# A change to a kernel

A Trainium2 kernel in raw Bass. Each change is traced through the code before it is run; then its result is given, and at the end why.

## The inputs

From the reference program:

~~~python
kernel_name = 'mk_audio_tower_d1_tok_audfeat768_r4_da238d'
~~~

The reference program's inputs, by name, type and shape:

~~~text
x: float32 [64, 256, 192]
L0_tok_W_w: float32 [192, 192]
L0_tok_W_b: float32 [192]
L0_tok_b: float32 [192]
L0_tok_V_w: float32 [1, 192]
L0_tok_V_b: float32 [1]
L0_tok_P_w: float32 [192, 192]
L0_tok_P_b: float32 [192]
L0_attn_basis_w: float32 [64, 192]
L0_attn_core: float32 [64, 64]
L0_attn_head_residual: float32 [12, 64, 64]
L0_attn_value_w: float32 [192, 192]
L0_attn_value_b: float32 [192]
L0_ffn_gate_weight: float32 [8, 192]
L0_ffn_gate_bias: float32 [8]
L0_ffn_w1: float32 [8, 128, 192]
L0_ffn_w2: float32 [8, 192, 128]
L0_ffn_w3: float32 [8, 128, 192]
L0_ffn_sw1: float32 [128, 192]
L0_ffn_sw2: float32 [192, 128]
L0_ffn_sw3: float32 [128, 192]
~~~

## The kernel

This version passes the check below. Parts that the changes do not touch are left out, as marked.

~~~python
import numpy as np
import concourse.bass as bass
from concourse import mybir
from contextlib import ExitStack
F32 = mybir.dt.float32
F16 = mybir.dt.float16
I32 = mybir.dt.int32
ALU = mybir.AluOpType
ACT = mybir.ActivationFunctionType
AX = mybir.AxisListType
B, S, D = 64, 256, 192
PL, STRIDE = 4, 2
P = (S - PL) // STRIDE + 1
NH, R = 12, 64
HD = D // NH
HV = HD + 1
U = 4
NU = NH // U
UW = U * P
NP = NH // 2
QW = NP * P
E, TOPK, G = 8, 2, 4
I = 128
NE = E + 1
CUT = D + 1 - 128
SHIFT = 2.0 ** 15
TB = 4
NG = B // TB
LAST = B + 14
# ... lines 30 to 36 stand in the diff
FFN_MAX, FFN_ROW, FFN_TOP, FFN_ALL, FFN_SCALES = 14, 17, 17, 20, 20
EARLY = (E, 0)
HI_SPLITS = {21 + m: (("w2", "w3", "w1")[m // 2], EARLY[m % 2]) for m in range(6)}
LO_SPLITS = {23: ("w2", E, 0), 24: ("w2", 0, 0)}
LO_SPLITS.update({25 + m: (("w3", "w1")[m // 4], EARLY[m // 2 % 2], m % 2) for m in range(8)})
OVERWRITES = {18: (2, 2), 27: (4, 6), 45: (6, 10)}
HI_TILES = {4: "w3", 6: "w1", 8: "w2"}
LO_TILES = {7: ("w3", 0), 8: ("w3", 1), 9: ("w1", 0), 10: ("w1", 1), 11: ("w2", 0)}
def tile_of(n):
    return (n, E) if n < NG else ((n - NG) % NG, (n - NG) // NG)
def next_expert(n):
    e = (n - NG) // NG + 1
    return e if n >= NG and e < E else None
def his(e):
    return 6 + 3 * e
def los(e):
    return 10 + 5 * e
# ... lines 54 to 58 left out
    for it in range(LAST):
# ... lines 60 to 62 left out
def audio_tower(nc, x, x_t, w_tok, b_tok, v_tok, vb_tok, p_tok, attn_w, attn_vb, core, head_res,
                gate_w, gate_b, w1, w3, w2, eye, out):
    with ExitStack() as ctx:
# ... lines 66 to 77 left out
        eye_s = sb("eye_s", [128, 128])
        eye16 = sb("eye16", [128, 128], F16)
        AW = 128 + D
        attn_hi = sb("attn_hi", [128, 3, AW], F16)
        attn_lo = sb("attn_lo", [128, 2, AW], F16)
# ... lines 83 to 89 left out
        head_hi = sb("head_hi", [128, NP, 128], F16)
        head_lo = sb("head_lo", [128, NP, 128], F16)
        stage = sb("stage", [128, 64 * 53])
        gate_raw = sb("gate_raw", [128, 3, E])
        head_raw = stage[:, 0:NH * R].rearrange("p (h s) -> p h s", h=NH)
# ... lines 95 to 97 left out
        NSC = 7
        BASIS, VALUE, GATE, HEADS, W1, W3, W2 = range(NSC)
        amax = sb("amax", [128, NSC])
# ... lines 101 to 105 left out
        amax_diag = sb("amax_diag", [4, 4])
        ones_row = sb("ones_row", [4, 128])
        power = sb("power", [128, NSC])
        inverse = sb("inverse", [128, NSC])
# ... lines 110 to 123 left out
        pooled = sb("pooled", [P, 2, D + 1])
# ... lines 125 to 145 left out
        attn_raw = q_a[:].rearrange("p a n -> p (a n)").bitcast(F32)[:, 0:3 * AW].rearrange("p (a n) -> p a n", a=3)
# ... lines 147 to 169 left out
        inner_lo = over_b[:, 4 * GW:6 * GW].rearrange("p (a n) -> p a n", a=2)
        zd = q_pair[:].rearrange("p a n -> p (a n)").rearrange("p (r n) -> p r n", r=3)
        HALF = GW // 2
        sizes = (("sig", E), ("biased", E), ("masked", E), ("rank", E), ("cmp", E),
                 ("group", G), ("group_rank", G), ("group_cmp", G), ("norm", 1))
        room, at = {}, 0
        for name, width in sizes:
            room[name] = stage[0:P, at:at + B * width].rearrange("p (b e) -> p b e", e=width)
            at += B * width
        sig, biased, masked, rank, comp = (room[n] for n in ("sig", "biased", "masked", "rank", "cmp"))
        group, group_rank, group_cmp, norm = (room[n] for n in ("group", "group_rank", "group_cmp", "norm"))
        tok_bank, pool_bank, lat_bank, turn_bank = (bank(n) for n in ("tok_b", "pool_b", "lat_b_", "turn_b"))
        q_bank, max_bank, s_bank, ctx_bank = (bank(n) for n in ("q_bank", "max_b", "s_bank", "ctx_b"))
        banks = [tok_bank, pool_bank, lat_bank, s_bank, q_bank, max_bank, ctx_bank, turn_bank]
        att_ps = turn_bank[0:P, 0:NU * 128].rearrange("p (h d) -> p h d", d=32)
        lat16 = lat_bank[:, :].bitcast(F16)
        turn16 = turn_bank[:, :].bitcast(F16)
        s = {n: sem(n) for n in (
            "tok_params", "attn_params", "head_params", "w1_params", "w3_params", "w2_params",
            "amax_part", "amaxT_psum", "amax_diag", "amax_psum", "ffn_amax", "ffn_rows", "ffn_top", "ffn_all", "prep", "consts", "tok_ready", "attn_ready", "heads_ready", "ffn_scaled",
            "ffn_hi", "ffn_lo", "expert_in0", "expert_in1", "zd_in0", "zd_in1", "zd_in2",
            "xT_in0", "xT_in1", "wins_in0", "wins_in1", "shifted0", "shifted1",
            "max_rows0", "max_rows1", "max_rows2", "spread0", "spread1", "spread2",
            "tok_psum", "pooledT_psum", "h_psum", "z1T_psum", "lat_psum",
            "val_psum", "q_psum", "max_psum", "s_psum", "ctx_psum", "maxT_psum", "att_psum",
            "z2T_psum", "logit_psum",
            "tanh_done", "win_exp", "pooledT_copied", "h_copied", "xn1", "z1T_copied", "lat_hi", "q_hi",
            "exp_done", "maxT_copied", "ctxT_copied", "xn2", "z2_hi", "z2T_copied",
            "score_done", "win_max_done", "win_z_done", "win_r_done", "stats1", "mv1", "lat_lo", "val_done",
            "q_lo", "max_done", "max_hi", "max_hl_done", "recip_done", "att_done", "res_done", "stats2", "mv2",
            "logits_copied",
            "prod_done", "half_done", "pooled_done", "vpe_done", "rstd_done", "shift1", "shift2",
            "z1_hi", "z1_done", "z2_done", "lat_copied",
            "gate_tanh", "gate_step", "ranks_started", "h1_psum", "h3_psum", "silu_done", "inner_done",
            "inner_hi_done", "inner_lo_done", "y_psum", "acc_done", "last_acc", "stored",
        )}
        block = ctx.enter_context(nc.Block())
        @block.sync
        def _(sp):
# ... lines 209 to 246 left out
            for dst, src in ((v_tok_s[:], v_tok), (vb_s[:], vb_tok), (eye_s[:], eye)):
                sp.dma_start(dst, src).then_inc(s["tok_params"], 16)
            load_frames(0)
            sp.dma_start(head_raw, head_res).then_inc(s["head_params"], 16)
            sp.dma_start(core_raw, core).then_inc(s["head_params"], 16)
            load_tokens(1)
            for dst, src in ((attn_raw, attn_w), (gate_raw[:], gate_w)):
# ... lines 254 to 258 left out
            def step(it):
# ... lines 260 to 270 left out
                if it == FFN_ROW:
                    sp.wait_ge(s["ffn_amax"], 10)
                    sp.dma_start(amax_row[:].rearrange("o (p c) -> o p c", c=3), amax[:, W1:NSC]
                                 ).then_inc(s["ffn_rows"], 16)
                if it == FFN_ALL:
                    sp.wait_ge(s["ffn_top"], 1)
                    sp.dma_start(amax_all[:, W1:NSC], amax_top_ffn[:].unsqueeze(1).to_broadcast([1, 128, 3])
                                 ).then_inc(s["ffn_all"], 16)
# ... lines 279 to 301 left out
            def store(first, count):
                for rows in (slice(0, 112), slice(112, P)):
# ... lines 304 to 325 left out
        def _(pool):
            for m, (place, value) in enumerate((
# ... lines 328 to 331 left out
                pool.memset(place, value).then_inc(s["consts"], 1)
                pool.wait_ge(s["consts"], m + 1)
            def weigh(n):
                if on(n):
                    pool.wait_ge(s["win_exp"], n + 1)
                    pool.wait_ge(s[f"wins_in{n % 2}"], 16 * (n // 2 + 1))
                    pool.tensor_tensor(wins[0:P, n % 2, :, :], wins[0:P, n % 2, :, :],
                                       win_e[:, n % 2, :].unsqueeze(2).to_broadcast([P, PL, D]),
                                       ALU.mult).then_inc(s["prod_done"], 1)
# ... lines 341 to 373 left out
            def first_shift(n):
                if on(n):
                    pool.wait_ge(s["rstd_done"], n + 1)
                    pool.tensor_scalar(shift[:, n % 2, 0:1], mv[:, n % 2, 0, 0:1], rstd[:, n % 2, 0:1], -1.0,
                                       ALU.mult, ALU.mult).then_inc(s["shift1"], 1)
            def second_shift(n):
                if LAG <= n < B + LAG:
                    pool.wait_ge(s["rstd_done"], n + 1)
                    pool.tensor_scalar(shift[:, n % 2, 1:2], mv[:, n % 2, 1, 0:1], rstd[:, n % 2, 1:2], -1.0,
                                       ALU.mult, ALU.mult).then_inc(s["shift2"], 1)
# ... lines 384 to 389 left out
            def first_lo(n):
                if on(n):
                    pool.wait_ge(s["z1_hi"], n + 1)
                    pool.tensor_tensor(z1[:, n % 2, D:2 * D], xn1[:, n % 2, :], z1[:, n % 2, 0:D],
                                       ALU.subtract).then_inc(s["z1_done"], 1)
# ... lines 395 to 398 left out
            def second_lo(n):
                if on(n):
                    pool.wait_ge(s["xn2"], n + 1)
                    pool.wait_ge(s["z2_hi"], n + 1)
                    pool.tensor_tensor(z2[:, n % 2, D:2 * D], xn2[:, n % 2, :], z2[:, n % 2, 0:D],
                                       ALU.subtract).then_inc(s["z2_done"], 1)
            def inner_los(n, half_):
                for m in range(2):
# ... lines 407 to 409 left out
                    part = slice(m * HALF, (m + 1) * HALF)
                    pool.tensor_tensor(inner_lo[:, half_, part], inner[:, half_, part], inner_hi[:, half_, part],
                                       ALU.subtract).then_inc(s["inner_lo_done"], 1)
            def step(it):
# ... lines 414 to 424 left out
                if it in HI_SPLITS:
                    name, e = HI_SPLITS[it]
                    pool.wait_ge(s["ffn_scaled"], 1)
                    if name == "w2":
                        pool.tensor_scalar(w2_hi[:, e, :], w2_raw[:, e, :], inverse[:, W2:W2 + 1], None,
                                           ALU.mult).then_inc(s["ffn_hi"], 1)
                    else:
                        c, raw, hi, lo = ffn[name]
                        cols = slice(e * I, (e + 1) * I)
                        pool.tensor_scalar(hi[:, :, cols], raw[:, :, cols], inverse[:, c:c + 1], None,
                                           ALU.mult).then_inc(s["ffn_hi"], 1)
# ... lines 436 to 447 left out
        def _(act):
# ... lines 449 to 460 left out
            def copy_pooledT(n):
                if on(n):
# ... lines 463 to 465 left out
                    act.activation(pooledT[:, n % 2, :], pool_bank[:, 0:2 * P],
                                   ACT.Copy).then_inc(s["pooledT_copied"], 1)
            def copy_h(n):
                if on(n):
                    act.wait_ge(s["h_psum"], n + 1)
                    act.wait_ge(s["win_r_done"], n + 1)
                    act.activation(res[:, n, :], pool_bank[0:P, 0:D], ACT.Copy,
                                   scale=win_r[:, n % 2, :]).then_inc(s["h_copied"], 1)
            def first_norm(n):
                if on(n):
# ... lines 476 to 478 left out
                    act.activation(xn1[:, n % 2, :], res[:, n, :], ACT.Identity, bias=shift[:, n % 2, 0:1],
                                   scale=rstd[:, n % 2, 0:1]).then_inc(s["xn1"], 1)
            def copy_z1T(n):
                if on(n):
# ... lines 483 to 486 left out
                    act.activation(z1T[:, n % 2, :, :], lat16[:, 0:384].rearrange("p (c n) -> p c n", c=3)[:, :, 0:P],
                                   ACT.Copy).then_inc(s["z1T_copied"], 1)
            def latent_low_rows(n):
                if on(n):
# ... lines 491 to 493 left out
                    act.activation(lat_d[R:128, n % 2, P:2 * P], lat_bank[R:128, 0:P], ACT.Copy)
            def latent_high_rows(n):
                if on(n):
                    act.activation(lat_d[0:R, n % 2, 0:P], lat_bank[0:R, 0:P], ACT.Copy)
            def latent_again(n):
                if on(n):
                    if n >= RING:
                        act.wait_ge(s["s_psum"], NU * (n - RING + 1))
                    act.activation(lat_a[0:R, n % RING, :], lat_bank[0:R, 0:P], ACT.Copy).then_inc(s["lat_hi"], 1)
            def query_hi(u, n):
                if on(n):
# ... lines 505 to 507 left out
                    act.activation(q_pair[:, n % 2, u * 2 * P:(u + 1) * 2 * P], q_bank[:, 0:2 * P],
                                   ACT.Copy).then_inc(s["q_hi"], 1)
            def copy_maxT(n):
                if on(n):
# ... lines 512 to 514 left out
                    act.activation(max_hlT[:, n % 2, :], lat16[0:2 * NH, 0:P], ACT.Copy).then_inc(s["maxT_copied"], 1)
            def exps(u, n):
                if on(n):
                    if u == 0 and n == 0:
                        act.wait_ge(s["heads_ready"], 1)
# ... lines 520 to 522 left out
                    act.activation(probs[:, (NU * n + u) % 4, :], s_bank[0:P, 0:UW], ACT.Exp,
                                   scale=exp_scale[0:P, :]).then_inc(s["exp_done"], 1)
            def copy_ctxT(n):
                if on(n):
# ... lines 527 to 529 left out
                    act.activation(ctxT[:, n % 2, :], ctx_bank[:, 0:NU * P], ACT.Copy).then_inc(s["ctxT_copied"], 1)
            def second_norm(n):
                if on(n):
                    act.wait_ge(s["shift2"], n + 1)
                    if n >= 2:
                        act.wait_ge(s["z2_done"], n - 1)
                    act.activation(xn2[:, n % 2, :], res[:, n, :], ACT.Identity, bias=shift[:, (n + LAG) % 2, 1:2],
                                   scale=rstd[:, (n + LAG) % 2, 1:2]).then_inc(s["xn2"], 1)
            def second_hi(n):
                if on(n):
                    act.wait_ge(s["shift2"], n + 1)
                    if n >= 2:
                        act.wait_ge(s["z2T_psum"], n - 1)
                    act.activation(z2[:, n % 2, 0:D], res[:, n, :], ACT.Identity, bias=shift[:, (n + LAG) % 2, 1:2],
                                   scale=rstd[:, (n + LAG) % 2, 1:2]).then_inc(s["z2_hi"], 1)
            def copy_z2T(n):
                if on(n):
                    act.wait_ge(s["z2T_psum"], n + 1)
                    if n in OVERWRITES:
                        act.wait_ge(s["ffn_hi"], OVERWRITES[n][0])
                        act.wait_ge(s["ffn_lo"], OVERWRITES[n][1])
                    act.activation(z2T[:, n, :, :], turn16[:, 0:384].rearrange("p (c n) -> p c n", c=3)[:, :, 0:P],
                                   ACT.Copy).then_inc(s["z2T_copied"], 1)
            def silus(n, half_):
                act.wait_ge(s["h1_psum"], n + 1)
                if n >= 2:
                    act.wait_ge(s["inner_done"], 2 * (n - 1))
                act.activation(silu[:, half_, :], banks[half_][:, 0:TB * P], ACT.Silu,
                               scale=power[:, W1:W1 + 1]).then_inc(s["silu_done"], 1)
            def inner_his(n, half_):
                for m in range(2):
                    act.wait_ge(s["inner_done"], 2 * n + m + 1)
                    if n >= 2 and m == 0:
                        act.wait_ge(s["y_psum"], n - 1)
                    part = slice(m * HALF, (m + 1) * HALF)
                    act.activation(inner_hi[:, half_, part], inner[:, half_, part],
                                   ACT.Copy).then_inc(s["inner_hi_done"], 1)
            def step(it):
                copy_ctxT(it - 11)
                query_hi(2, it - 9)
                copy_z1T(it - 8)
                exps(0, it - 10)
                second_hi(it - 12)
                latent_low_rows(it - 8)
                latent_high_rows(it - 8)
                latent_again(it - 8)
                second_norm(it - 12)
                exps(1, it - 10)
                copy_h(it - 6)
                query_hi(0, it - 8)
                copy_maxT(it - 9)
                exps(2, it - 10)
                first_norm(it - 7)
                window_exp(it - 3)
                query_hi(1, it - 8)
                tanh(it - 1)
                copy_pooledT(it - 5)
                copy_z2T(it - 13)
                part = LOADS.get(it)
                if part == "w2":
                    act.dma_start(w2_raw, w2).then_inc(s["w2_params"], 16)
                elif part == "w3":
                    act.dma_start(w3_raw, w3.rearrange("p (a n) -> p a n", a=3)).then_inc(s["w3_params"], 16)
                elif part == "w1":
                    act.dma_start(w1_raw, w1.rearrange("p (a n) -> p a n", a=3)).then_inc(s["w1_params"], 16)
                if it == B + 11:
                    silus(0, 0)
                if it == B + 12:
                    inner_his(0, 0)
                    silus(1, 1)
                if it == B + 13:
                    inner_his(1, 1)
            walk(step)
            act.wait_ge(s["logits_copied"], B)
            act.activation(logits[:], logits[:], ACT.Tanh, scale=gate_scale[0:P, :]).then_inc(s["gate_tanh"], 1)
            def expert_hi(name, e):
                if name == HI_TILES[4]:
                    act.wait_ge(s[f"expert_in{e % 2}"], 16 * 3 * ((e + 1) // 2))
                if name == "w2":
                    act.activation(w2_hi[:, e, :], again["w2"][:, e % 2, :], ACT.Copy,
                                   scale=inverse[:, W2:W2 + 1]).then_inc(s["ffn_hi"], 1)
                else:
                    c, raw, hi, lo = ffn[name]
                    act.activation(hi[:, :, e * I:(e + 1) * I], again[name][:, e % 2, :, :], ACT.Copy,
                                   scale=inverse[:, c:c + 1]).then_inc(s["ffn_hi"], 1)
# ... lines 615 to 620 left out
        def _(dve):
            prepared = [0]
            def link(ins):
                prepared[0] += 1
                ins.then_inc(s["prep"], 1)
                dve.wait_ge(s["prep"], prepared[0])
            def scale_of(c0, c1):
                link(dve.tensor_scalar(amax_all[:, c0:c1], amax_all[:, c0:c1], 2.0 ** -100, None, ALU.max))
                link(dve.tensor_scalar(power[:, c0:c1].bitcast(I32), amax_all[:, c0:c1].bitcast(I32),
                                       0x7F800000, None, ALU.bitwise_and))
                link(dve.reciprocal(inverse[:, c0:c1], power[:, c0:c1]))
            def split(hi, lo, raw, lo_raw, hi_part, c):
                link(dve.tensor_scalar(hi, raw, inverse[:, c:c + 1], None, ALU.mult))
                link(dve.scalar_tensor_tensor(lo, lo_raw, inverse[:, c:c + 1], hi_part, ALU.mult, ALU.subtract))
            link(dve.memset(ctx_bank[:, :], 0.0))
            dve.wait_ge(s["tok_params"], 16 * 5)
            link(dve.tensor_copy(eye16[:], eye_s[:]))
            dve.tensor_tensor(w_tok_s[96:128, 1, :], w_tok_s[96:128, 1, :], b_tok_s[96:128, :],
                              ALU.add).then_inc(s["tok_ready"], 1)
            def biggest(c, src, axis):
                return dve.tensor_reduce(amax[:, c:c + 1], src, axis, ALU.max, apply_absolute_value=True)
            def make_heads():
                dve.wait_ge(s["head_params"], 16 * 2)
                link(dve.tensor_reduce(head_sum, head_raw.rearrange("p h s -> p s h"), AX.X, ALU.add))
                link(dve.tensor_tensor(core_raw, core_raw, head_sum, ALU.subtract))
                link(dve.tensor_scalar(core_raw, core_raw, 1.0 / NH, None, ALU.mult))
                link(dve.tensor_tensor(head_raw, head_raw, core_raw.unsqueeze(1).to_broadcast([128, NH, R]),
                                       ALU.add))
            def measure_attn():
                dve.wait_ge(s["attn_params"], 16 * 5)
                link(biggest(BASIS, attn_raw[:, 0:2, 0:128], AX.XY))
                link(biggest(VALUE, attn_raw[:, 0:2, 128:AW], AX.XY))
                link(biggest(GATE, gate_raw[:, 0:2, :], AX.XY))
                biggest(HEADS, head_raw, AX.XY).then_inc(s["amax_part"], 1)
            def spread_amax():
                dve.wait_ge(s["amaxT_psum"], 1)
                link(dve.tensor_reduce(amax_top[:], s_bank[0:4, 0:128], AX.X, ALU.max))
                link(dve.tensor_scalar(amax_top[:], amax_top[:], 2.0 ** -100, None, ALU.max))
                link(dve.tensor_scalar(amax_top[:].bitcast(I32), amax_top[:].bitcast(I32), 0x7F800000, None,
                                       ALU.bitwise_and))
                dve.tensor_tensor(amax_diag[:], eye_s[0:4, 0:4], amax_top[:].to_broadcast([4, 4]),
                                  ALU.mult).then_inc(s["amax_diag"], 1)
            def split_attn():
                dve.wait_ge(s["amax_psum"], 1)
                link(dve.tensor_copy(power[:, 0:4], s_bank[:, 128:132]))
                link(dve.reciprocal(inverse[:, 0:4], power[:, 0:4]))
                split(attn_hi[:, :, 0:128], attn_lo[:, :, 0:128], attn_raw[:, :, 0:128],
                      attn_raw[:, 0:2, 0:128], attn_hi[:, 0:2, 0:128], BASIS)
                split(attn_hi[:, :, 128:AW], attn_lo[:, :, 128:AW], attn_raw[:, :, 128:AW],
                      attn_raw[:, 0:2, 128:AW], attn_hi[:, 0:2, 128:AW], VALUE)
                link(dve.memset(gate_hl[:, 2, 1, :], 0.0))
                split(gate_hl[:, :, 0, :], gate_hl[:, 0:2, 1, :], gate_raw[:], gate_raw[:, 0:2, :],
                      gate_hl[:, 0:2, 0, :], GATE)
                dve.tensor_scalar(gate_scale[:], power[:, GATE:GATE + 1], 0.5, None,
                                  ALU.mult).then_inc(s["attn_ready"], 1)
            def split_heads():
                pair_raw = head_raw.rearrange("p (q a) s -> p q (a s)", a=2)
                split(head_hi[:], head_lo[:], pair_raw, pair_raw, head_hi[:], HEADS)
                link(dve.tensor_tensor(exp_scale[:], power[:, BASIS:BASIS + 1], power[:, BASIS:BASIS + 1], ALU.mult))
                link(dve.tensor_tensor(exp_scale[:], exp_scale[:], power[:, HEADS:HEADS + 1], ALU.mult))
                dve.tensor_scalar(exp_scale[:], exp_scale[:], R ** -0.5, None, ALU.mult).then_inc(s["heads_ready"], 1)
            def measure(name, m):
                dve.wait_ge(s[f"{name}_params"], 16)
                if name == "w2":
                    src, c = w2_raw[:, 3 * m:3 * m + 3, :], W2
                else:
                    src, c = ffn[name][1][:, 0:2, m * FW // 9:(m + 1) * FW // 9], ffn[name][0]
                col = 3 * (c - W1) + m
                dve.tensor_reduce(amax_ffn[:, col:col + 1], src, AX.XY, ALU.max,
                                  apply_absolute_value=True).then_inc(s["ffn_amax"], 1)
            def join_amax():
                dve.wait_ge(s["ffn_amax"], 9)
                dve.tensor_reduce(amax[:, W1:NSC], amax_ffn[:].rearrange("p (k c) -> p k c", c=3), AX.X,
                                  ALU.max).then_inc(s["ffn_amax"], 1)
            def top_amax():
                dve.wait_ge(s["ffn_rows"], 16)
                dve.tensor_reduce(amax_top_ffn[:], amax_row[:].rearrange("o (p c) -> o c p", c=3), AX.X,
                                  ALU.max).then_inc(s["ffn_top"], 1)
            def scale_ffn():
                dve.wait_ge(s["ffn_all"], 16)
                scale_of(W1, NSC)
                link(dve.tensor_scalar(inner_scale[:], inverse[:, W1:W1 + 1], 0.25, None, ALU.mult))
                link(dve.tensor_tensor(down_scale[:], power[:, W1:W1 + 1], power[:, W3:W3 + 1], ALU.mult))
                link(dve.tensor_tensor(down_scale[:], down_scale[:], power[:, W2:W2 + 1], ALU.mult))
                dve.tensor_scalar(down_scale[:], down_scale[:], 4.0, None, ALU.mult).then_inc(s["ffn_scaled"], 1)
            def lo_half(name, e, half_, raw):
                c = {"w1": W1, "w3": W3, "w2": W2}[name]
                if name == "w2":
                    out_, left, hi_part, rows = w2_lo[:, e, :], raw, w2_hi[:, e, :], slice(0, 128)
                else:
                    hi, lo = ffn[name][2:4]
                    cols = slice(e * I, (e + 1) * I)
                    rows, src = ((slice(0, 128), 0) if half_ == 0 else
                                 (slice(0, R), 1) if name == "w1" else (slice(R, 128), 2))
                    out_, left, hi_part = lo[rows, half_, cols], raw[rows, src, :], hi[rows, src, cols]
                dve.scalar_tensor_tensor(out_, left, inverse[rows, c:c + 1], hi_part,
                                         ALU.mult, ALU.subtract).then_inc(s["ffn_lo"], 1)
# ... lines 718 to 722 left out
                lo_half(name, e, half_, again[name][:, e % 2])
            def score_token(c, n):
                if on(n):
                    if c == 0:
                        dve.wait_ge(s["tanh_done"], n + 1)
                        if n >= 2:
                            dve.wait_ge(s["win_exp"], n - 1)
                    ins = dve.tensor_tensor_reduce(
                        out=dot[:, c, :], in0=tok_bank[:, c * D:(c + 1) * D], in1=v_tok_s[:], scale=1.0,
                        scalar=vb_s[:, 0:1], op0=ALU.mult, op1=ALU.add, accum_out=score[:, n % 2, c:c + 1])
                    if c == 1:
                        ins.then_inc(s["score_done"], 1)
            def window_max(n):
                if on(n):
                    dve.wait_ge(s[f"shifted{n % 2}"], 16 * (n // 2 + 1))
                    dve.tensor_reduce(win_top[:, n % 2, :], score[0:P, n % 2, :], AX.X, ALU.max,
                                      negate=True).then_inc(s["win_max_done"], 1)
            def window_sum(n):
                if on(n):
                    dve.wait_ge(s["win_exp"], n + 1)
                    if n >= 2:
                        dve.wait_ge(s["pooledT_psum"], n - 1)
                    dve.tensor_reduce(pooled[:, n % 2, D:D + 1], win_e[:, n % 2, :], AX.X,
                                      ALU.add).then_inc(s["win_z_done"], 1)
            def window_recip(n):
                if on(n):
                    dve.wait_ge(s["win_z_done"], n + 1)
                    if n >= 2:
                        dve.wait_ge(s["h_copied"], n - 1)
                    dve.reciprocal(win_r[:, n % 2, :], pooled[:, n % 2, D:D + 1]).then_inc(s["win_r_done"], 1)
            def first_stats(n):
                if on(n):
                    dve.wait_ge(s["h_copied"], n + 1)
                    if n >= 1:
                        dve.wait_ge(s["mv1"], n)
                    dve.bn_stats(stats[:, 0, :], res[:, n, :]).then_inc(s["stats1"], 1)
            def first_mean(n):
                if on(n):
# ... lines 761 to 764 left out
            def latent_lo(n):
                if on(n):
                    dve.wait_ge(s["lat_hi"], n + 1)
                    dve.tensor_tensor(lat_a[R:128, n % RING, :], lat_bank[R:128, 0:P], lat_d[R:128, n % 2, P:2 * P],
                                      ALU.subtract).then_inc(s["lat_lo"], 1)
            def value_copy(n):
                if on(n):
# ... lines 772 to 774 left out
                    dve.scalar_tensor_tensor(
                        vals[:, n % 2, :, 0:HD], max_bank[0:P, 0:D].rearrange("p (h d) -> p h d", d=HD),
                        power[0:P, VALUE:VALUE + 1], value_b[0:P, :].rearrange("p (h d) -> p h d", d=HD),
                        ALU.mult, ALU.add).then_inc(s["val_done"], 1)
            def query_lo(u, n):
                if on(n):
                    dve.wait_ge(s["q_hi"], NU * n + u + 1)
                    cols = slice(u * 2 * P, (u + 1) * 2 * P)
                    dve.tensor_tensor(q_lows[:, n % 2, cols], q_bank[:, 0:2 * P], q_pair[:, n % 2, cols],
                                      ALU.subtract).then_inc(s["q_lo"], 1)
# ... lines 785 to 790 left out
            def max_hi(n):
                if on(n):
# ... lines 793 to 795 left out
                    dve.tensor_scalar(max_hl[:, n % 2, 0:NH], row_max[:, n % 2, :], -1.0 / SHIFT, None,
                                      ALU.mult).then_inc(s["max_hi"], 1)
            def max_lo(n):
                if on(n):
                    dve.wait_ge(s["max_hi"], n + 1)
                    dve.scalar_tensor_tensor(max_hl[:, n % 2, NH:2 * NH], row_max[:, n % 2, :], -1.0 / SHIFT,
                                             max_hl[:, n % 2, 0:NH], ALU.mult, ALU.subtract
                                             ).then_inc(s["max_hl_done"], 1)
            def attention_recip(n):
                if on(n):
                    dve.wait_ge(s["att_psum"], n + 1)
                    dve.reciprocal(recip[:], att_ps[:, :, HD]).then_inc(s["recip_done"], 1)
            def attention_scale(n):
                if on(n):
                    dve.wait_ge(s["recip_done"], n + 1)
                    dve.tensor_tensor(att_ps[:, :, 0:HD], att_ps[:, :, 0:HD],
                                      recip[:].unsqueeze(2).to_broadcast([P, NH, HD]),
                                      ALU.mult).then_inc(s["att_done"], 1)
# ... lines 814 to 835 left out
            def inners(n, half_):
                dve.wait_ge(s["silu_done"], n + 1)
                dve.wait_ge(s["h3_psum"], n + 1)
                for m in range(2):
                    part = slice(m * HALF, (m + 1) * HALF)
                    dve.scalar_tensor_tensor(inner[:, half_, part], banks[2 + half_][:, part], inner_scale[:],
                                             silu[:, half_, part], ALU.mult, ALU.mult).then_inc(s["inner_done"], 1)
            def accumulate(n, g, e, half_):
# ... lines 844 to 846 left out
                for b in range(TB):
# ... lines 848 to 850 left out
                    ins = dve.scalar_tensor_tensor(r, y, weight, r, ALU.mult, ALU.add)
# ... lines 852 to 855 left out
            def step(it):
# ... lines 857 to 862 left out
                second_mean(it - 11)
                value_copy(it - 9)
                first_stats(it - 6)
                window_recip(it - 4)
                query_lo(0, it - 8)
                window_max(it - 3)
                gate_logits(it - 14)
                first_mean(it - 6)
                maxima(0, it - 8)
                window_sum(it - 3)
                query_lo(1, it - 8)
                score_token(0, it - 1)
                maxima(1, it - 8)
                score_token(1, it - 1)
                query_lo(2, it - 8)
                attention_recip(it - 10)
# ... lines 879 to 886 stand in the diff
                if it == HEADS_SPLIT:
                    split_heads()
                if it in CHUNKS:
                    measure(*CHUNKS[it])
                if it == FFN_MAX:
                    join_amax()
                if it == FFN_TOP:
                    top_amax()
                if it == FFN_SCALES:
                    scale_ffn()
                if it in LO_SPLITS:
                    split_lo(*LO_SPLITS[it])
                if it == B + 11:
                    inners(0, 0)
                if it == B + 13:
                    inners(1, 1)
            walk(step)
# ... lines 904 to 908 left out
            def compare(out_, val, tmp, n, d):
                then(dve.tensor_tensor(tmp[:, :, 0:n - d], val[:, :, 0:n - d], val[:, :, d:n], ALU.is_ge))
                then(dve.tensor_tensor(out_[:, :, d:n], out_[:, :, d:n], tmp[:, :, 0:n - d], ALU.add))
                then(dve.tensor_tensor(out_[:, :, 0:n - d], out_[:, :, 0:n - d], tmp[:, :, 0:n - d], ALU.subtract))
            def of_group(values):
                return (values.rearrange("p b g -> p (b g)").unsqueeze(2).to_broadcast([P, B * G, E // G]))
            def gate_part(m):
                pair = biased.rearrange("p b (g e) -> p b g e", e=E // G)
                in_pairs = masked.rearrange("p b (g e) -> p (b g) e", e=E // G)
                if m == 0:
                    dve.wait_ge(s["gate_tanh"], 1)
                    then(dve.tensor_scalar(sig, logits[:], 0.5, 0.5, ALU.mult, ALU.add))
# ... lines 921 to 930 left out
                elif m == 4:
                    then(dve.tensor_scalar(group_cmp, group_rank, 1.5, None, ALU.is_lt))
                    then(dve.tensor_scalar(group, group_cmp, 1e30, -1e30, ALU.mult, ALU.add))
                elif m == 5:
                    then(dve.tensor_tensor(in_pairs, biased.rearrange("p b (g e) -> p (b g) e", e=E // G),
                                           of_group(group_cmp), ALU.mult))
# ... lines 937 to 939 left out
                elif m == 5 + E:
                    then(dve.scalar_tensor_tensor(masked, rank, TOPK - 0.5, sig, ALU.is_lt, ALU.mult))
                    then(dve.tensor_reduce(norm[:, :, 0], masked, AX.X, ALU.add))
                elif m == 6 + E:
                    then(dve.tensor_scalar(norm, norm, 1e-6, None, ALU.add))
                    then(dve.reciprocal(norm, norm))
                    then(dve.tensor_scalar(norm, norm, down_scale[0:P, :], None, ALU.mult))
                else:
                    then(dve.tensor_tensor(choice[:], masked, norm.to_broadcast([P, B, E]), ALU.mult))
# ... lines 949 to 963 left out
        def _(pe):
            def mm(out_, lhsT, rhs, start=True, stop=True):
                return pe.matmul(out_, lhsT, rhs, start=start, stop=stop)
            def split_product(out_, left, right):
                terms = [(0, 0), (1, 0), (2, 0), (0, 1), (1, 1)]
                for m, (tile, lo) in enumerate(terms):
# ... lines 970 to 976 left out
            def token_layer(c, n):
                if on(n):
                    if c == 0:
                        if n == 0:
                            pe.wait_ge(s["consts"], 1)
                            pe.wait_ge(s["tok_ready"], 1)
                        pe.wait_ge(s[f"xT_in{n % 2}"], 16 * (n // 2 + 1))
                        if n >= 1:
                            pe.wait_ge(s["score_done"], n)
                    for tile, k in enumerate((KT, KT + 1)):
                        last = mm(tok_bank[:, c * D:(c + 1) * D], xT[0:k, n % 2, tile, c * 128:(c + 1) * 128],
                                  w_tok_s[0:k, tile, :], start=(tile == 0), stop=(tile == 1))
                    if c == 1:
                        last.then_inc(s["tok_psum"], 1)
            def bank_free(*readers):
                for done, n in readers:
# ... lines 993 to 1002 stand in the diff
                if on(n):
                    bank_free(*readers)
                    pe.wait_ge(s["pooled_done"], n + 1)
                    pe.wait_ge(s["win_z_done"], n + 1)
                    for tile, at in enumerate((0, CUT)):
                        last = pe.transpose(pool_bank[:, tile * P:(tile + 1) * P], pooled[:, n % 2, at:at + 128],
                                            eye_s[0:P, 0:P])
                    last.then_inc(s["pooledT_psum"], 1)
            def pooled_layer(n, *readers):
                if on(n):
                    bank_free(*readers)
                    if n == 0:
                        pe.wait_ge(s["attn_params"], 16 * 5)
                    pe.wait_ge(s["pooledT_copied"], n + 1)
                    for tile in range(2):
                        last = mm(pool_bank[0:P, 0:D], pooledT[:, n % 2, tile * P:(tile + 1) * P], p_tok_s[:, tile, :],
# ... lines 1019 to 1025 left out
            def latent_layer(n, *readers):
                if on(n):
                    if n == 0:
                        pe.wait_ge(s["attn_ready"], 1)
                    bank_free(*readers)
                    pe.wait_ge(s["z1T_copied"], n + 1)
                    split_product(lat_bank[:, 0:P], lambda tile, lo: (attn_lo if lo else attn_hi)[:, tile, 0:128],
# ... lines 1033 to 1038 left out
            def queries(u, n):
                if on(n):
                    if u == 0 and n == 0:
                        pe.wait_ge(s["heads_ready"], 1)
# ... lines 1043 to 1046 left out
                    for k in range(2):
                        o = q_bank[:, k * P:(k + 1) * P]
                        mm(o, head_hi[:, 2 * u + k, :], lat_a[:, n % RING, :], stop=False)
                        last = mm(o, head_lo[:, 2 * u + k, :], lat_a[:, n % RING, :], start=False)
# ... lines 1051 to 1062 left out
            def value_layer(n, u, before):
                if on(n):
                    if n == 0:
                        pe.wait_ge(s["attn_ready"], 1)
# ... lines 1067 to 1069 left out
                    split_product(max_bank[0:P, 0:D], lambda tile, lo: z1T[:, n % 2, tile, :],
                                  lambda tile, lo: (attn_lo if lo else attn_hi)[:, tile, 128:AW]
                                  ).then_inc(s["val_psum"], 1)
            def scores(u, n):
                if on(n):
# ... lines 1075 to 1081 left out
                    cols = slice(u * UW, (u + 1) * UW)
                    mm(s_bank[0:P, 0:UW], lat_a[:, n % RING, :], q_a[:, n % RING, cols], stop=False)
                    mm(s_bank[0:P, 0:UW], lat_b[:, n % RING, :], q_b[:, n % RING, cols],
# ... lines 1085 to 1097 left out
            def attention_transposes(n, *readers):
                if on(n):
                    bank_free(*readers)
                    pe.wait_ge(s["ctxT_copied"], n + 1)
                    for u in range(NU):
                        last = pe.transpose(turn_bank[0:P, u * 128:(u + 1) * 128], ctxT[:, n % 2, u * P:(u + 1) * P],
                                            eye_s[:])
# ... lines 1105 to 1122 left out
            def full_row(n, first, opens):
                g, e = tile_of(n)
                z = z2T[:, TB * g:TB * g + TB, :, :]
                cols = slice(e * I, (e + 1) * I)
                hi, lo, read, each, done = ((w3_hi, w3_lo, "inner_done", 2, "h3_psum") if first else
# ... lines 1128 to 1131 left out
                mm(h, hi[:, 0, cols], z[:, :, 0, :], start=opens, stop=False)
                mm(h, hi[:, 1, cols], z[:, :, 1, :], start=False, stop=False)
                mm(h, hi[:, 2, cols], z[:, :, 2, :], start=False, stop=False)
# ... lines 1135 to 1140 left out
            def half_rows(n, opens):
                g, e = tile_of(n)
                z = z2T[:, TB * g:TB * g + TB, :, :]
                cols = slice(e * I, (e + 1) * I)
# ... lines 1145 to 1154 left out
            def down(n, e, half_):
                if n >= 2:
                    pe.wait_ge(s["acc_done"], n - 1)
                for b in range(TB):
# ... lines 1159 to 1161 left out
                    cols = slice(b * P, (b + 1) * P)
# ... lines 1163 to 1166 left out
            def step(it):
                max_transpose(it - 9, (s["lat_lo"], it - 8), (s["z1T_copied"], it - 8), (s["maxT_copied"], it - 10))
                scores(2, it - 10)
                gate_layer(it - 14, (s["res_done"], it - 11), (s["z2T_copied"], it - 14), (s["logits_copied"], it - 15))
                token_layer(1, it - 1)
                max_scores(0, it - 8, vals_before=it - 9)
                queries(1, it - 8)
                second_transposes(it - 13, (s["logits_copied"], it - 14), (s["res_done"], it - 11), (s["z2T_copied"], it - 14))
                pooled_transposes(it - 5, (s["h_copied"], it - 6), (s["pooledT_copied"], it - 6))
                weighted(it - 10)
                max_scores(1, it - 8)
                queries(2, it - 8)
                first_transposes(it - 7, (s["maxT_copied"], it - 9), (s["lat_lo"], it - 8), (s["z1T_copied"], it - 8))
                scores(0, it - 9)
                attention_transposes(it - 10, (s["z2T_copied"], it - 13), (s["logits_copied"], it - 14), (s["res_done"], it - 11))
                max_scores(2, it - 8)
                latent_layer(it - 7, (s["z1T_copied"], it - 7), (s["maxT_copied"], it - 9), (s["lat_lo"], it - 8))
                token_layer(0, it)
                scores(1, it - 9)
# ... lines 1186 to 1191 stand in the diff
                    wait_all(("score_done", B), ("maxT_copied", B), ("lat_lo", B), ("z2T_copied", TB),
                             ("ffn_hi", his(0)), ("ffn_lo", los(0)))
                    full_row(0, 0, True)
                if it == B + 9:
                    full_row(0, 2, True)
                if it == B + 10:
                    wait_all(("h_copied", B), ("exp_done", NU * B), ("z2T_copied", 3 * TB))
                    half_rows(0, False)
                    half_rows(1, True)
                if it == B + 11:
                    full_row(1, 0, False)
                if it == B + 12:
                    full_row(1, 2, False)
                if it == B + 13:
                    wait_all(("q_lo", NU * B), ("max_done", NU * B), ("val_done", B), ("ctxT_copied", B))
                    down(0, E, 0)
# ... lines 1208 to 1256 left out
        "core": np.tile(v["L0_attn_core"], (2, 1)),
# ... lines 1258 to 1275 left out
~~~

## The check

Each version is built for the chip and then run in the instruction-level simulator with its race detector on. The run must end, and the outputs must be finite and agree with the reference within bounds. A version can fail by a data race, a semaphore race, a deadlock, NaN or inf, wrong values, a read of memory that it has not written, or a refusal by the build. The simulator fills memory that was never written with NaN and refuses most reads of bytes that still belong to an earlier tile. The race detector takes semaphore waits and drains, with what follows from them, as order. Queue order serves between TensorE's matmuls and transposes, except in the row-tile case below; on another engine it does not order a compute instruction's write after an earlier compute instruction's read, whatever the distance. It also counts as data races, when nothing orders them, two engines on one PSUM bank and 32-partition quadrant, reads included; two matmuls from different row tiles of one tiling mode into one bank and quadrant; and two Pool instructions in which different Q7 cores both read or both write the same 16 partitions, the cores being counted from each operand's start partition. A wait on an engine's compute instruction covers its earlier compute instructions. Most reads of SBUF or PSUM bytes last written under another tensor's name are refused, padding included.

## Change 1, to the kernel above

~~~diff
--- before.py
+++ after.py
@@ -30,7 +30,7 @@
 KT = D // 2
 LAG = 4
 RING = 3
-HEADS_MADE, AMAX_SPREAD, ATTN_SPLIT, HEADS_SPLIT = 1, 2, 3, 4
+HEADS_MADE, ATTN_MEASURED, AMAX_TURNED, AMAX_SPREAD, ATTN_SPLIT, HEADS_SPLIT = 1, 2, 3, 4, 4, 5
 LOADS = {2: "w2", 3: "w3", 5: "w1"}
 CHUNKS = {5: ("w2", 0), 6: ("w2", 1), 7: ("w2", 2), 8: ("w3", 0), 9: ("w3", 1), 10: ("w3", 2),
           11: ("w1", 0), 12: ("w1", 1), 13: ("w1", 2)}
@@ -879,8 +879,9 @@
                 maxima(2, it - 8)
                 if it == HEADS_MADE:
                     make_heads()
-                if it == AMAX_SPREAD:
+                if it == ATTN_MEASURED:
                     measure_attn()
+                if it == AMAX_TURNED:
                     spread_amax()
                 if it == ATTN_SPLIT:
                     split_attn()
@@ -993,10 +994,11 @@
                     if on(n):
                         pe.wait_ge(done, n + 1)
                         return
+            def turn_amax():
+                pe.wait_ge(s["amax_part"], 1)
+                pe.transpose(s_bank[0:4, 0:128], amax[:, 0:4], eye_s[:]).then_inc(s["amaxT_psum"], 1)
             def spread_amax():
                 pe.wait_ge(s["consts"], 12)
-                pe.wait_ge(s["amax_part"], 1)
-                pe.transpose(s_bank[0:4, 0:128], amax[:, 0:4], eye_s[:]).then_inc(s["amaxT_psum"], 1)
                 pe.wait_ge(s["amax_diag"], 1)
                 mm(s_bank[:, 128:132], ones_row[:], amax_diag[:]).then_inc(s["amax_psum"], 1)
             def pooled_transposes(n, *readers):
@@ -1186,6 +1188,8 @@
                 pooled_layer(it - 5, (s["pooledT_copied"], it - 5), (s["h_copied"], it - 6))
                 value_layer(it - 8, 2, it - 8)
                 queries(0, it - 7)
+                if it == AMAX_TURNED:
+                    turn_amax()
                 if it == AMAX_SPREAD:
                     spread_amax()
                 if it == B + 8:
~~~

### Trace

1. The hunks, in order.
 - Constants: `HEADS_MADE, ATTN_MEASURED, AMAX_TURNED, AMAX_SPREAD, ATTN_SPLIT, HEADS_SPLIT` become 1, 2, 3, 4, 4, 5 (six names, six values). The old values were 1, 2, 3, 4 for four names.
 - DVE step: `measure_attn()` at trip 2, `spread_amax()` at trip 3, `split_attn()` at 4, `split_heads()` at 5. Touches `amax`, `amax_top`, `amax_diag`, `s_bank`, `power`, `inverse`.
 - PE definitions: the transpose into `s_bank[0:4, 0:128]` and its `amax_part` wait move to `turn_amax`; the product into `s_bank[:, 128:132]` stays with the waits `consts` 12 and `amax_diag` 1.
 - PE step: `turn_amax()` at trip 3, `spread_amax()` at trip 4, both at the step's end.

2. Does the transpose lose an order by dropping `consts` 12? It reads `amax[:, 0:4]` and `eye_s`. The four columns come from `biggest(...)`: three linked, the last with `.then_inc(s["amax_part"], 1)`, which covers the earlier ones. `eye_s` is loaded under `tok_params`, and DVE ran `dve.wait_ge(s["tok_params"], 16 * 5)` before the increment. Waiting for `amax_part` 1 therefore carries both. No byte read comes from the Pool memsets.

3. Does the product still have its operands? `ones_row` is covered by `consts` 12, kept in front. `amax_diag` is written by DVE at trip 3 after linked steps and increments `amax_diag` to 1. The product also follows the DVE read of `s_bank[0:4, 0:128]`, since that read is linked before the increment. So PE write against DVE read of the bank is ordered, and the transpose and the K=4 product in one bank are separated by the chain transpose, `amaxT_psum`, DVE, `amax_diag`.

4. Deadlock, first trips.
 - Trip 2: DVE scores token 1, needing `tanh_done` 2 and so PE's `token_layer(1, 1)` in PE trip 2. Then it measures, waiting on `attn_params` 80 from the sync prologue. It signals `amax_part` = 1.
 - Trip 3: PE runs `token_layer(1, 2)`, then `token_layer(0, 3)` waits `score_done` 3, which DVE gives in trip 3 before `spread_amax`. PE then turns and signals `amaxT_psum` = 1. DVE at its trip end waits for exactly that.
 - Trip 4: PE's `token_layer(0, 4)` waits `score_done` 4, given in DVE trip 4 by `score_token(1, 3)`, before `split_attn`. PE's end waits `amax_diag` 1, from DVE trip 3. DVE's `split_attn` then gets `amax_psum` 1. No cycle.

5. Is equal trip 4 for PE's spread and DVE's `split_attn` a fault? In trip 4 PE waits only for DVE work placed before `split_attn`, so the pair advances.

6. Trip 5: DVE runs `split_heads`, then `measure("w2", 0)`. PE's `pooled_transposes(0)` and `pooled_layer(0)` need `win_z_done` 1, `pooled_done` and `attn_params`; none needs `heads_ready`.

7. First consumers of the split results: `latent_layer(0)` at PE trip 7 waits `attn_ready` 1 (DVE trip 4). `queries(0, 0)` at PE trip 7 waits `heads_ready` 1 (DVE trip 5). `exps(0, 0)` at trip 10 waits `heads_ready` too. Both are signalled earlier than needed, and PE's trips 5 and 6 feed no cycle.

8. Is raw data overwritten before the later `split_heads`? `head_raw` lies in `stage`, `attn_raw` in `q_a`. `attn_raw` is last read at trip 4 as before. The ACT loads of `w2`, `w3`, `w1` at 2, 3, 5 carry no printed wait, and ACT trip 5 is ordered through `tok_psum` and `score_done` 4 only behind the scores of DVE trip 4, not its old `split_heads`; an overlap with `stage` would already have raced. The gate rooms in `stage` are written after the walk. The layout lines 95-97 and 147-169 are left out.

9. Middle trips: `s_bank[:, 128:132]` is read at DVE trip 4; `scores(0, 0)` writes that bank at PE trip 9, after PE's `attn_ready` wait at trip 7. `join_amax` at 14 writes `amax[:, W1:NSC]`, columns 4 to 6, disjoint from the transposed 0 to 3. Trips near `LAST` contain none of the moved calls.

10. Values: the same instructions in the same order on each engine for this chain, each running once. Semaphores `amax_part`, `amaxT_psum`, `amax_diag`, `amax_psum` each rise once and are met at 1. Operand legality is unchanged: PE writes PSUM and DVE reads it with one PSUM input, as the Trainium skill's PSUM page requires.

11. Weighing: nothing fails on the printed lines. The riskiest new access is the K=4 product into `s_bank` a trip after the transpose, closed by `pe.wait_ge(s["amax_diag"], 1)`. The remaining doubt is a hidden writer of `stage` near trip 5. The forecast is a pass.

Verdict before the run: it passes the check (chance of passing: 91 in 100).

### Result

The version failed with a data race.

~~~text
RaceCondition: Single-core race (core 0)
WRITE(pooled) without proper synchronization with prior op WRITE(pooled) which is Pool instruction #6, but this WRITE is only synchronized with Pool instructions through #5.
Prior Instruction I-1483 :  PL Memset wait:S[consts]>=1 out=[dt.float32@pooled_set+192:[[386, 127], [193, 2]]] mode=Const constant=1065353216  update:S[consts]++1
Current Instruction I-8965 : DVE TensorReduce wait:S[win_exp]>=1 out=[dt.float32@pooled_set+192:[[386, 127], [1, 1]]] in=[dt.float32@win_e_set:[[8, 127], [1, 4]]] op=AluOpType.add axis=AxisListType.X  update:S[win_z_done]++1
  F
~~~

## Trying a fix

The message pairs Pool's memset of column 192 of both `pooled` slots, which raises `consts` from 1 to 2, with the DVE reduction of `window_sum(0)` in trip 3. DVE is covered only through Pool instruction #5, and the memset is #6. Before the change, PE's `pe.wait_ge(s["consts"], 12)` preceded the transpose, and DVE's `spread_amax` at the end of trip 2 took that order through `amaxT_psum`. Now `turn_amax` has no `consts` wait, and `AMAX_TURNED` = 3 puts DVE's wait behind `window_sum(0)`. Restoring PE's wait there would come too late. The repair must order DVE after the memset before `window_sum(0)` in trip 3. A wait for 12 in `measure_attn`, at the end of trip 2, restores it at the old place and also serves `window_recip(0)` and other early DVE work.

~~~diff
--- before.py
+++ after.py
@@ -648,4 +648,5 @@
                                        ALU.add))
             def measure_attn():
+                dve.wait_ge(s["consts"], 12)
                 dve.wait_ge(s["attn_params"], 16 * 5)
                 link(biggest(BASIS, attn_raw[:, 0:2, 0:128], AX.XY))
~~~

DVE now meets `consts` 12 before trip 3, so `window_sum(0)` follows the memset on both `pooled` slots. The printed Pool memsets wait only on `consts`, and DVE already depended on all 12 in trip 2, so no new cycle is expected. PE gets the same order through `amax_part` and keeps its own wait in `spread_amax`. The remaining risk is an ordering of left-out overlays against `split_heads`, now in trip 5. A pass is likely. Chance of passing: 86 in 100.

The patched version passed the check.

The run confirms that a wait for `consts` 12 before DVE's trip 3 removes the race, and that no second fault was hidden; the patched version was not run on a chip. The patch cures the fault and keeps the later spread and splits. A count of 2 would do for the memset named, so 12 asks for more than this race needs, but it restores the order that DVE had. The list of memsets is left out, so whether another of them needs that order cannot be read here. No other printed place needs mending.

## Why change 1 failed

A wait on one engine also orders, through semaphores, what other engines do afterwards; moving it later takes that order from whatever they do before its effect reaches them again, unless another path gives it. The message shows such a lost order, and the Trainium skill's overview agrees: engines run independently and need a semaphore. On a chip, a memset landing last would replace the exponential sum by 1.0, which `window_recip` then inverts; startup timing makes that loss unlikely.

The trace in hindsight. Step 2 stopped too early. It asked what the moved `pe.wait_ge(s["consts"], 12)` guarded and looked only at the transpose's own operands: "No byte read comes from the Pool memsets". The wait also ordered everything on DVE after `amaxT_psum`. Step 4 ran DVE trip 3 but passed over `window_sum(it - 3)`, and step 6 named `win_z_done` without asking who else writes that column. `pooled` holds `D + 1` columns, so a constant in the last one was worth checking. The list of memsets stands in the left-out lines, so the printed code shows the lost order but not the other write; the message names it.

Step 10's "the same order on each engine" holds only inside the moved chain; against `window_sum(0)` the order changed. Step 8's "would already have raced" was unproved: a `win_max_done` link into ACT trip 5 could have protected the old trip-4 `split_heads`, but not one at trip 5. The pass of the patched version, which keeps `split_heads` at trip 5, shows no race there. Step 8's "`attn_raw` is last read at trip 4 as before" was also false: `split_attn` ran at trip 3 before the change, so that last read moved one trip later, which no run faults. Step 11 weighed the wrong risks: it named the K=4 product and a hidden writer of `stage`, and left out the DVE work that had inherited the moved wait. The deadlock trace in step 4 agrees with the patched version's pass.

To carry over. When a wait is moved later or dropped from one engine's chain, list every access on engines that inherited its order through other semaphores, up to the place where that order returns, and check each against the instructions the wait covered, here the setup memsets, not only the operands of the instruction next to it.
